# A change to a kernel

A Trainium2 kernel in raw Bass. Each change is traced through the code before it is run; then its result is given, and at the end why.

## The kernel

This version passes the check below. Parts that the changes do not touch are left out, as marked.

~~~python
import math
from contextlib import ExitStack
import concourse.bass as bass
from concourse import mybir
P = 128
BATCH, SEQ, DM = 2, 512, 256
TPB = SEQ // P
NT = BATCH * TPB
KD = DM // P
EPS = 1e-5
DI, DS, NH, HD, DCONV = 512, 128, 8, 64, 4
CD = DI + 2 * DS
CT = CD // P
IN_PROJ = DI + CD + NH
# ... lines 15 to 22 stand in the diff
YR, ER, NR = 4, 3, 4
DEPTH = 16
AIM = TOPK - DEPTH // 2
# ... lines 26 to 31 stand in the diff
F32 = mybir.dt.float32
BF16 = mybir.dt.bfloat16
I32 = mybir.dt.int32
U32 = mybir.dt.uint32
ALU = mybir.AluOpType
# ... lines 37 to 44 stand in the diff
    pass
def place(nc, ctx):
    def sb(name, shape, dt=F32):
        return ctx.enter_context(nc.sbuf_tensor(name, shape, dt))
    T = Tiles()
    T.x = sb("x", [P, NT, DM])
    T.xn = sb("xn", [P, NT, DM])
    T.xnT = sb("xnT", [P, BATCH, KD, SEQ])
    T.ln_st = sb("ln_st", [P, NT, 6])
    T.ln_mv = sb("ln_mv", [P, NT, 2])
    T.ln_ve = sb("ln_ve", [P, NT])
# ... lines 56 to 63 stand in the diff
    T.w_ra = sb("w_ra", [P, KD, NE + P])
    T.w1 = sb("w1", [P, KD, FF])
    T.b1l = sb("b1l", [P, FF])
    T.w2a = sb("w2a", [P, FT, DM + P])
    T.b2l = sb("b2l", [P, DM])
    T.ident = sb("ident", [P, P])
    T.ones = sb("ones", [P, P])
    T.upto = sb("upto", [P, P])
    T.after = sb("after", [P, P])
    T.half = sb("half", [P, NT])
    T.iota16 = sb("iota16", [P, DEPTH])
# ... lines 75 to 80 stand in the diff
    T.ps = ctx.enter_context(nc.psum_tensor("ps", [P, 8, 512], F32))
    return T
def start_up(nc, T, d):
    with ExitStack() as ctx:
        s_load = ctx.enter_context(nc.semaphore("s_load"))
        s_zero = ctx.enter_context(nc.semaphore("s_zero"))
        s_const = ctx.enter_context(nc.semaphore("s_const"))
        s_nw = ctx.enter_context(nc.semaphore("s_nw"))
        loads = [
# ... lines 90 to 99 left out
            (T.wq[:, :, :], d["wq"].rearrange("(k p) e -> p k e", p=P)),
            (T.wk[:, :, :], d["wk"].rearrange("(k p) e -> p k e", p=P)),
            (T.wv[:, :, :], d["wv"].rearrange("(k p) e -> p k e", p=P)),
# ... lines 103 to 108 stand in the diff
            def _(sp):
                for dst, src in loads:
                    sp.dma_start(dst, src).then_inc(s_load, 16)
                sp.wait_ge(s_load, 16 * len(loads))
            @block.gpsimd
            def _(pool):
                pool.memset(T.ident[:, :], 0.0).then_inc(s_zero, 1)
                pool.memset(T.ones[:, :], 1.0).then_inc(s_zero, 1)
                pool.memset(T.mask_b[:, :], 0.0).then_inc(s_zero, 1)
                pool.memset(T.ident_b[:, :], 0.0).then_inc(s_zero, 1)
                pool.memset(T.half[:, :], -0.5).then_inc(s_zero, 1)
                pool.memset(T.minus1[:, :], -1.0).then_inc(s_zero, 1)
                for e in range(DEPTH):
                    pool.memset(T.iota16[:, e:e + 1], float(e)).then_inc(s_zero, 1)
                pool.wait_ge(s_zero, 6 + DEPTH)
                pool.affine_select(out=T.ident[:, :], in_=T.ident[:, :], compare_op=ALU.not_equal, fill=1.0, base=0,
                                   pattern=[[-1, P]], channel_multiplier=1).then_inc(s_const, 1)
                pool.affine_select(out=T.ident_b[:, :], in_=T.ident_b[:, :], compare_op=ALU.not_equal, fill=1.0, base=0,
                                   pattern=[[-1, P]], channel_multiplier=1).then_inc(s_const, 1)
                pool.affine_select(out=T.upto[:, :], in_=T.ones[:, :], compare_op=ALU.is_ge, fill=0.0, base=0,
                                   pattern=[[1, P]], channel_multiplier=-1).then_inc(s_const, 1)
                pool.affine_select(out=T.after[:, :], in_=T.ones[:, :], compare_op=ALU.is_gt, fill=0.0, base=0,
                                   pattern=[[-1, P]], channel_multiplier=1).then_inc(s_const, 1)
                pool.affine_select(out=T.mask_b[:, :], in_=T.mask_b[:, :], compare_op=ALU.is_ge, fill=NEG, base=PRE,
# ... lines 133 to 143 stand in the diff
                dve.wait_ge(s_load, 16 * len(loads))
# ... lines 145 to 151 stand in the diff
                for sem in (s_load, s_zero, s_const, s_nw):
                    pool.sem_clear(sem)
class Norm:
    def __init__(self, nc, ctx, T, tag):
        def sem(name):
            return ctx.enter_context(nc.semaphore(f"{tag}_{name}"))
        self.T = T
        self.stat = sem("stat")
        self.mean = sem("mean")
        self.var_eps = sem("var_eps")
# ... lines 162 to 165 left out
    def vector(self, dve, b):
        T, lo, hi = self.T, b * TPB, (b + 1) * TPB
# ... lines 168 to 173 left out
        dve.tensor_scalar(T.ln_ve[:, lo:hi], T.ln_mv[:, lo:hi, 1], EPS, None, ALU.add).then_inc(self.var_eps, 1)
# ... lines 175 to 179 left out
        T, lo, hi = self.T, b * TPB, (b + 1) * TPB
        pool.wait_ge(self.var_eps, b + 1)
        pool.tensor_tensor(T.ln_r[:, lo:hi], T.ln_ve[:, lo:hi], T.half[:, lo:hi], ALU.pow).then_inc(self.rstd, 1)
    def tensor(self, pe, b):
        T = self.T
        for t in range(TPB):
            pe.wait_ge(self.normed, b * TPB + t + 1)
            for k in range(KD):
                last = pe.transpose(T.ps[:, k, t * P:(t + 1) * P], T.xn[:, b * TPB + t, k * P:(k + 1) * P],
                                    T.ident[:, :])
        last.then_inc(self.turned, 1)
    def scalar(self, act, b):
        T = self.T
        act.wait_ge(self.turned, b + 1)
        act.activation(T.xnT[:, b, :, :], T.ps[:, 0:KD, :], ACT.Copy).then_inc(self.ready, 1)
def mamba(nc, T):
    with ExitStack() as ctx:
        def sb(name, shape, dt=F32):
            return ctx.enter_context(nc.sbuf_tensor("m_" + name, shape, dt))
        def sem(name):
            return ctx.enter_context(nc.semaphore("m_" + name))
        ps = T.ps
        acc = sb("acc", [P, 2, SEQ])
        xcT = sb("xcT", [P, CT, SEQ])
        zs = sb("zs", [P, TPB, DI])
        NS = TPB * NH
        sm = sb("sm", [P, 12, NS])
        v, rl, na, u, s1, s2, s3, s4, dts, a, dw, _ = [sm[:, i, :] for i in range(12)]
# ... lines 208 to 221 left out
        sq = sb("sq", [P, DI])
        ygT = sb("ygT", [P, 2, ET, P])
        ssq = sb("ssq", [P, NT])
        msq = sb("msq", [P, NT])
        rr = sb("rr", [P, NT])
        norm = Norm(nc, ctx, T, "m_ln")
        s_xbc = sem("xbc")
        s_pre = sem("pre")
        s_cv = sem("cv")
        s_conv = sem("conv")
        s_silu = sem("silu")
# ... lines 233 to 262 left out
        s_x = sem("x")
        s_dve = sem("dve")
        block = ctx.enter_context(nc.Block())
# ... lines 266 to 271 left out
        def _(pe):
            for b in range(BATCH):
                xT = T.xnT[:, b, :, :]
                if b:
                    pe.wait_ge(s_x, b * TPB)
# ... lines 277 to 389 left out
        def _(pool):
            for b in range(BATCH):
                norm.gpsimd(pool, b)
                pool.wait_ge(s_ex, b + 1)
                pool.wait_ge(s_a, b + 1)
                pool.tensor_tensor(dw, ex[:, 1, :], dts, ALU.mult).then_inc(s_dw, 1)
                for c in range(TPB):
                    n, q = b * TPB + c, (b * TPB + c) % 2
                    if n >= 2:
                        pool.wait_ge(s_seg, n - 1)
                    pool.tensor_tensor(rhs_a[:, q, :, :], T.upto[:, :].unsqueeze(1).to_broadcast([P, NH, P]),
                                       per_head(a[:, c * NH:(c + 1) * NH], P), ALU.mult).then_inc(s_ra, 1)
                    pool.wait_ge(s_xh, n + 1)
                    if n >= 2:
                        pool.wait_ge(s_yg, n - 1)
                    pool.tensor_tensor(heads(xd[:, q, :]), heads(xh[:, q, :]), per_head(T.rows[:, R_D:R_D + NH]),
                                       ALU.mult).then_inc(s_xd, 1)
                    pool.wait_ge(s_dw, b + 1)
                    if c >= 2:
                        pool.wait_ge(s_stp, b * (TPB - 1) + c - 1)
                    elif b:
                        pool.wait_ge(s_stp, b * (TPB - 1))
                    pool.tensor_tensor(heads(xw[:, q, :]), heads(xh[:, q, :]), per_head(dw[:, c * NH:(c + 1) * NH]),
                                       ALU.mult).then_inc(s_xw, 1)
                    pool.wait_ge(s_msq, n + 1)
                    pool.tensor_tensor(rr[:, n:n + 1], msq[:, n:n + 1], T.half[:, 0:1], ALU.pow).then_inc(s_rr, 1)
# ... lines 416 to 418 left out
            def link(ins):
                done[0] += 1
                ins.then_inc(s_dve, 1)
                dve.wait_ge(s_dve, done[0])
# ... lines 423 to 508 left out
def ffn(nc, T, tag, out=None):
    with ExitStack() as ctx:
        def sb(name, shape, dt=F32):
            return ctx.enter_context(nc.sbuf_tensor(f"{tag}_{name}", shape, dt))
        def sem(name):
            return ctx.enter_context(nc.semaphore(f"{tag}_{name}"))
        ps = T.ps
        lg = sb("lg", [P, NT, NE])
        top = sb("top", [P, NT, NE])
# ... lines 518 to 534 left out
        xa = sb("xa", [P, 2, 3, DM])
        norm = Norm(nc, ctx, T, tag + "_ln")
# ... lines 537 to 543 left out
        s_h0 = sem("h0")
# ... lines 545 to 549 left out
        s_xa = sem("xa")
# ... lines 551 to 553 left out
        s_x = sem("x")
        s_out = sem("out")
        s_dve = sem("dve")
        block = ctx.enter_context(nc.Block())
# ... lines 558 to 620 left out
        def _(act):
            for b in range(BATCH):
                norm.scalar(act, b)
                for g in range(b * TPB, (b + 1) * TPB):
                    act.wait_ge(s_neg, g + 1)
                    act.activation(pr[:, g, :], lg[:, g, :], ACT.Exp, bias=neg[:, g:g + 1],
                                   accum_out=psum_[:, g:g + 1]).then_inc(s_pr, 1)
                    act.activation(pk[:, g, :], top[:, g, 0:2], ACT.Exp, bias=neg[:, g:g + 1]).then_inc(s_pr, 1)
                act.wait_ge(s_tmTp, (b + 1) * TPB)
                act.activation(tmT[:, :, :], ps[:, TP:TP + 2, :], ACT.Copy).then_inc(s_tmT, 1)
                if b:
                    act.wait_ge(s_dn, b * TPB)
                def gelu(f, s, ready, done):
                    i = b * FT + f
                    act.wait_ge(ready, i + 1)
                    act.activation(aT[:, s, f, :], ps[:, HB[f % 4], :], ACT.Gelu_apprx_tanh,
                                   bias=T.cols[:, C_B1 + f:C_B1 + f + 1]).then_inc(done, 1)
                for f in range(FT):
                    gelu(f, 0, s_h0, s_g0)
                    if f:
                        gelu(f - 1, 1, s_h1, s_g1)
                gelu(FT - 1, 1, s_h1, s_g1)
                for t in range(TPB):
                    g = b * TPB + t
                    act.wait_ge(s_t2p, g + 1)
                    act.activation(t2T[:, g % 2, :], ps[:, TP, 0:P], ACT.Copy).then_inc(s_t2T, 1)
        @block.gpsimd
        def _(pool):
            for b in range(BATCH):
                norm.gpsimd(pool, b)
        @block.vector
        def _(dve):
            done = [0]
            def link(ins):
                done[0] += 1
                ins.then_inc(s_dve, 1)
                dve.wait_ge(s_dve, done[0])
            for b in range(BATCH):
# ... lines 659 to 689 left out
                for t in range(TPB):
# ... lines 691 to 696 left out
                    dve.tensor_tensor(t2[:, q, 2, :], t2[:, q, 0, :], t2[:, q, 1, :], ALU.add).then_inc(s_t2, 1)
                    link(dve.scalar_tensor_tensor(xa[:, q, 0, :], ps[:, DN[0], 0:DM], w[:, g, 0:1], T.x[:, g, :],
                                                  ALU.mult, ALU.add))
                    dve.scalar_tensor_tensor(xa[:, q, 1, :], ps[:, DN[1], 0:DM], w[:, g, 1:2], xa[:, q, 0, :],
                                             ALU.mult, ALU.add).then_inc(s_xa, 1)
# ... lines 702 to 705 left out
                    dve.tensor_tensor(T.x[:, g, :], ps[:, L2, 0:DM], xa[:, q, 2, :], ALU.add).then_inc(s_x, 1)
            dve.wait_ge(s_x, NT)
        @block.sync
        def _(sp):
            if out is not None:
                for g in range(NT):
                    b, t = divmod(g, TPB)
                    sp.wait_ge(s_x, g + 1)
                    sp.dma_start(out[b, t * P:(t + 1) * P, :], T.x[:, g, :]).then_inc(s_out, 16)
                sp.wait_ge(s_out, 16 * NT)
def attention(nc, T):
    with ExitStack() as ctx:
        def sb(name, shape, dt=F32):
            return ctx.enter_context(nc.sbuf_tensor("a_" + name, shape, dt))
        def sem(name):
            return ctx.enter_context(nc.semaphore("a_" + name))
        ps = T.ps
        WMAX = SEQ + PRE
        ROUNDS = TOPK // 8
# ... lines 725 to 730 stand in the diff
        bqs = sb("bqs", [P, QT])
        gram = sb("gram", [P, QT, P])
        k_sum = sb("k_sum", [P, QT, HPT])
        mom1 = sb("mom1", [P, TPB, AH])
        mom2 = sb("mom2", [P, TPB, AH])
        sd = sb("sd", [P, TPB, AH])
        tmp = sb("tmp", [P, TPB, AH])
        shift = sb("shift", [P, TPB, AH])
# ... lines 739 to 747 stand in the diff
        junk = sb("junk", [P, 3, GH, WMAX], BF16)
        c0 = sb("c0", [P, 2, GH])
# ... lines 750 to 752 left out
        off0 = sb("off0", [P, 2, GH])
        move = sb("move", [P, 2, GH])
# ... lines 755 to 760 stand in the diff
        thr = sb("thr", [P, 2, GH])
        after = sb("after", [P, 2, GH])
        bad = sb("bad", [P, 2, GH + 1])
# ... lines 764 to 777 stand in the diff
        s_qkT = sem("qkT")
# ... lines 779 to 784 stand in the diff
        s_gm = sem("gm")
        s_qt = sem("qt")
        s_qtok = sem("qtok")
# ... lines 788 to 797 left out
        s_c2 = sem("c2")
        s_thr1 = sem("thr1")
        s_thr2 = sem("thr2")
        s_m16 = sem("m16")
# ... lines 802 to 804 left out
        s_sel = sem("sel")
# ... lines 806 to 809 left out
        s_tailT = sem("tailT")
        s_ohT = sem("ohT")
        s_back = sem("back")
        s_vt = sem("vt")
        s_pv = sem("pv")
        s_on = sem("on")
        s_oTp = sem("oTp")
        s_oT = sem("oT")
        s_f = sem("f")
        s_x = sem("x")
        s_dve = sem("dve")
        s_pool = sem("pool")
        s_gen = sem("gen")
# ... lines 823 to 829 stand in the diff
        GPT = AH // GH
        GPB = TPB * GPT
        NG = BATCH * GPB
        LAG = 4
        def place_of(g):
            half, j = divmod(g % GPB, GPB // 2)
            return g // GPB, ((1, 2), (3, 0))[half][j % 2], j // 2 * GH
        def width(g):
            return (place_of(g)[1] + 1) * P + PRE
# ... lines 839 to 845 left out
        def _(pe):
            def project(b):
                xT = T.xnT[:, b, :, :]
                norm.tensor(pe, b)
# ... lines 850 to 857 stand in the diff
                    last.then_inc(s_qk, 1)
                for t in range(TPB):
                    if t >= 2:
                        pe.wait_ge(s_vs, b * TPB + t - 1)
                    for k in range(KD):
                        last = pe.matmul(ps[:, VB[t % 2], 0:DM], xT[:, k, t * P:(t + 1) * P], T.wv[:, k, :],
# ... lines 864 to 869 stand in the diff
                    if j >= 2:
                        pe.wait_ge(s_ktok, n - 1)
                    for m in range(QT):
                        last = pe.transpose(ps[:, KTB[j % 2], m * P:(m + 1) * P], kT[:, m, j * P:(j + 1) * P],
# ... lines 874 to 879 stand in the diff
                        pe.matmul(ps[:, GB[0], m * P:(m + 1) * P], kt, kt, start=(j == 0), stop=(j == TPB - 1))
                    for j in range(TPB):
                        last = pe.matmul(ps[:, GB[1], m:m + 1], k_tok[:, j, m * P:(m + 1) * P], T.ones[:, 0:1],
# ... lines 883 to 888 stand in the diff
                        pe.wait_ge(s_qtok, n - 1)
                    for m in range(QT):
# ... lines 891 to 896 stand in the diff
                    for m in range(QT):
                        q = qT[:, m, t * P:(t + 1) * P]
                        pe.matmul(ps[:, QGB[0], m * P:(m + 1) * P], q, gram[:, m, :], start=True, stop=True)
                        last = pe.matmul(ps[:, QGB[1], m * HPT:(m + 1) * HPT], q, k_sum[:, m, :], start=True, stop=True)
                    last.then_inc(s_qg, 1)
# ... lines 902 to 921 stand in the diff
                last.then_inc(s_sc, 1)
            def turn_tails(g):
                pe.wait_ge(s_tail, g + 1)
                if g:
                    pe.wait_ge(s_ohT, g)
                pe.transpose(ps[0:TAIL, HT, P:2 * P], tail[:, g % 2, :], T.ident[:, :]).then_inc(s_tt, 1)
# ... lines 928 to 935 left out
            def values(g, u):
                b, t, h0 = place_of(g)
                i = g * GH + u
# ... lines 939 to 961 stand in the diff
                for k in range(KD):
                    last = pe.matmul(ps[:, FO[n % 2], 0:DM], oT[:, n % 2, k, :], T.wo[:, k, :], start=(k == 0),
                                     stop=(k == KD - 1))
                last.then_inc(s_f, 1)
            for b in range(BATCH):
# ... lines 967 to 987 left out
                pe.wait_ge(s_x, (b + 1) * TPB)
        @block.scalar
        def _(act):
            act.activation(bqs[:, :], T.cols[:, C_BQ:C_BQ + QT], ACT.Copy, scale=AD ** -0.5).then_inc(s_bqs, 1)
            act.wait_ge(s_bqs, 1)
            def project(b):
                norm.scalar(act, b)
                for i in range(2 * QT):
                    m = i % QT
                    act.wait_ge(s_qk, b * 2 * QT + i + 1)
                    if i >= QT:
                        ins = act.activation(qT[:, m, :], ps[:, QB[i % 4], :], ACT.Identity, bias=bqs[:, m:m + 1],
                                             scale=AD ** -0.5)
                    else:
                        ins = act.activation(kT[:, m, 0:SEQ], ps[:, QB[i % 4], :], ACT.Identity,
                                             bias=T.cols[:, C_BK + m:C_BK + m + 1])
                    ins.then_inc(s_qkT, 1)
# ... lines 1005 to 1018 stand in the diff
                if g >= 2:
                    act.wait_ge(used, g - 1)
                if g:
                    act.wait_ge(done, g * GH)
# ... lines 1023 to 1030 stand in the diff
                    act.wait_ge(s_tp, (g - ER + 1) * GH)
                for u in range(GH):
# ... lines 1033 to 1053 stand in the diff
                               ACT.Copy).then_inc(s_oT, 1)
            for b in range(BATCH):
# ... lines 1056 to 1061 stand in the diff
                        count(k, 0, thr0[:, t, h0:h0 + GH], c0, s_c0, s_thr1)
                    if mine(b, k - 1):
# ... lines 1064 to 1077 left out
        def _(pool):
            done = [0]
            def link(ins):
                done[0] += 1
                ins.then_inc(s_pool, 1)
                pool.wait_ge(s_pool, done[0])
            pool.tensor_copy(kT[:, :, SEQ:WMAX], T.pre_k[:, :, :]).then_inc(s_one, 1)
            pool.memset(v[:, :, :, AD:AD + 1], 1.0).then_inc(s_one, 1)
            pool.memset(v[:, :, :, AD + 1:VW], 0.0).then_inc(s_one, 1)
            pool.memset(v_tail[:, :, :, :], 0.0).then_inc(s_one, 1)
            pool.wait_ge(s_one, 4)
            def first_thresholds(b):
                pool.wait_ge(s_mom, (b + 1) * TPB)
                if b:
                    pool.wait_ge(s_y, b * GPB * GH)
                    pool.wait_ge(s_c0, b * GPB * GH)
# ... lines 1094 to 1101 left out
                pool.tensor_tensor(shift[:, :, :], sd[:, :, :], mom1[:, :, :], ALU.subtract).then_inc(s_thr0, 1)
# ... lines 1103 to 1111 left out
            def secant(g):
# ... lines 1113 to 1125 left out
                if g >= 2:
                    pool.wait_ge(s_c2, (g - 1) * GH)
                    pool.wait_ge(s_m16, (g - 1) * GH)
                pool.tensor_tensor(thr2[:, q, :], thr1[:, q, :], step, ALU.subtract).then_inc(s_thr2, 1)
# ... lines 1130 to 1156 left out
        def _(dve):
            done = [0]
            def link(ins):
                done[0] += 1
# ... lines 1161 to 1180 stand in the diff
            def take_scores(g):
                b, t, h0 = place_of(g)
                dve.wait_ge(s_thr0, b + 1)
                if g >= YR:
                    dve.wait_ge(s_E, (g - YR + 1) * GH)
                    dve.wait_ge(s_c2, (g - YR + 1) * GH)
                    dve.wait_ge(s_nmax, g - YR + 1)
                    dve.wait_ge(s_sel, (g - YR + 1) * GH)
                for u in range(GH):
                    i = g * GH + u
                    dve.wait_ge(s_sc, i + 1)
                    dve.tensor_scalar(y[:, g % YR, u, 0:width(g)], wide(i)[:, 0:width(g)],
                                      shift[:, t, h0 + u:h0 + u + 1], None, ALU.add, ALU.max,
                                      accum_out=ymax[:, g % YR, u:u + 1]).then_inc(s_y, 1)
            def largest_below(g):
# ... lines 1196 to 1199 left out
                if g:
                    dve.wait_ge(s_m16, g * GH)
                for stage in range(4):
                    for u in range(GH):
# ... lines 1204 to 1213 left out
                        else:
                            dve.max(m16[:, q, u, 8:16], z).then_inc(s_m16, 1)
            def find_rank(g):
                t, q = place_of(g)[1], g % 2
                dve.wait_ge(s_m16, (g + 1) * GH)
                dve.wait_ge(s_c2, (g + 1) * GH)
# ... lines 1220 to 1222 left out
                for n, out in enumerate((thr, after)):
                    for u in range(GH):
                        ins = dve.scalar_tensor_tensor(picked[:, n, u, :], rank[:, t, :], c2[:, q, u:u + 1],
                                                       m16[:, q, u, n:n + DEPTH - 1], ALU.is_equal, ALU.mult,
                                                       accum_out=out[:, q, u:u + 1])
                link(ins)
                dve.scalar_tensor_tensor(bad[:, q, 0:GH], after[:, q, :], 0.0, thr[:, q, :], ALU.max, ALU.is_ge,
                                         accum_out=bad[:, q, GH:GH + 1]).then_inc(s_rank, 1)
            def general(g, u):
# ... lines 1232 to 1247 left out
                dve.sem_clear(s_gen)
            def probabilities(g):
# ... lines 1250 to 1260 left out
                for u in range(GH):
                    dve.scalar_tensor_tensor(E[:, g % ER, u, 0:wd], y[:, g % YR, u, 0:wd], thr[:, q, u:u + 1],
                                             E[:, g % ER, u, 0:wd], ALU.is_ge, ALU.mult).then_inc(s_sel, 1)
            def take_tail(g):
                t = place_of(g)[1]
                dve.wait_ge(s_sel, (g + 1) * GH)
                if g >= 2:
                    dve.wait_ge(s_tt, g - 1)
# ... lines 1269 to 1286 stand in the diff
                for t in range(TPB if b == 0 else 0):
                    link(dve.tensor_scalar(rank[:, t, :], T.iota16[:, 0:DEPTH - 1], 2.0,
                                           float((t + 1) * P + PRE - 2 * (TOPK - 1)), ALU.mult, ALU.add))
                for t in range(TPB):
                    dve.wait_ge(s_v, b * TPB + t + 1)
                    dve.tensor_tensor(v[:, t, :, 0:AD], ps[:, VB[t % 2], 0:DM].rearrange("p (h d) -> p h d", h=AH),
                                      T.rows[:, R_BV:R_BV + DM].rearrange("p (h d) -> p h d", h=AH),
                                      ALU.add).then_inc(s_vs, 1)
# ... lines 1295 to 1311 left out
            dve.wait_ge(s_x, NT)
        @block.sync
        def _(sp):
            sp.wait_ge(s_one, 4)
            for b in range(BATCH):
                if b:
                    sp.wait_ge(s_ht, b * GPB)
                sp.wait_ge(s_vs, (b + 1) * TPB)
                for u in range(GH):
                    rows = slice(u * PRE, (u + 1) * PRE)
                    sp.dma_start(v_tail[rows, 0:TPB - 1, u:AH:GH, :], v[0:PRE, 1:TPB, u:AH:GH, :]).then_inc(s_vt, 16)
                sp.dma_start(v_tail[:, TPB - 1, :, :], T.pre_v).then_inc(s_vt, 16)
            sp.wait_ge(s_vt, 16 * BATCH * (GH + 1))
# ... lines 1325 to 1332 stand in the diff
        ffn(nc, T, "f1")
        attention(nc, T)
        ffn(nc, T, "f2", out)
def prefix_values(pv):
    import numpy as np
    p = np.zeros((GH, PRE, AH // GH, GH, SLOT), pv.dtype)
    for u in range(GH):
# ... lines 1340 to 1345 stand in the diff
        lo, hi = -8.0, 8.0
        for _ in range(60):
# ... lines 1348 to 1362 left out
def kernel(**inputs):
    import numpy as np
    import concourse.bacc as bacc
    from concourse.bass_utils import run_bass_kernel_spmd
# ... lines 1367 to 1378 stand in the diff
                                bq, bk], axis=1),
        "rows": np.concatenate([a["attn_a_dt_bias"], a["attn_a_A_log"], a["attn_a_D"], a["ffn_br"], a["ffn_b2"],
# ... lines 1381 to 1383 left out
        "w_ra": np.concatenate([a["ffn_Wr"], a["ffn_A1"].reshape(NE * RK, DM).T], axis=1),
        "w1": a["ffn_W1"],
# ... lines 1386 to 1399 stand in the diff
        v = np.ascontiguousarray(v)
        arrays[f"in_{name}"] = v
# ... lines 1402 to 1406 left out
~~~

## The check

Each version is built for the chip and then run in the instruction-level simulator with its race detector on. The run must end, and the outputs must be finite and agree with the reference within bounds. A version can fail by a data race, a semaphore race, a deadlock, NaN or inf, wrong values, a read of memory that it has not written, or a refusal by the build. The simulator fills memory that was never written with NaN and refuses most reads of bytes that still belong to an earlier tile.

## Change 1, to the kernel above

~~~diff
--- before.py
+++ after.py
@@ -15,8 +15,8 @@
 ET = DI // P
 AH, AD, PRE, TOPK = 16, 16, 4, 64
 SLOT = 32
-QT = AH * SLOT // P
-HPT = P // SLOT
+QT = AH * AD // P
+HPT = P // AD
 SENT = -3.0e38
 NEG = -1.0e30
 GH = 4
@@ -26,6 +26,9 @@
 FAR = (DEPTH - 1.5) ** 2
 SHIFT = 5.0
 DIAG = P + PRE
+PARTS = 3
+K_PART, Q_PART = (0, 0, 0, 1, 1, 1, 2, 2), (0, 1, 2, 0, 1, 2, 0, 1)
+BLK = 2 * AD
 NE, RK, FF = 8, 16, 1024
 FT = FF // P
 LORA = 2.0
@@ -37,8 +40,8 @@
 ACT = mybir.ActivationFunctionType
 AX_X = mybir.AxisListType.X
 RADD = bass.bass_isa.ReduceOp.add
-C_CW, C_CB, C_NW, C_B1, C_BQ, C_BK = 0, 24, 30, 34, 42, 46
-NCOL = 50
+C_CW, C_CB, C_NW, C_B1, C_BQ, C_BK = 0, 24, 30, 34, 42, 44
+NCOL = 46
 R_DTB, R_AL, R_D, R_BR, R_B2, R_BV, R_BO = 0, 8, 16, 24, 32, 288, 544
 NROW = 800
 class Tiles:
@@ -56,8 +59,8 @@
     T.ln_r = sb("ln_r", [P, NT])
     T.cols = sb("cols", [P, NCOL])
     T.rows = sb("rows", [P, NROW])
-    T.wq = sb("wq", [P, KD, AH * SLOT])
-    T.wk = sb("wk", [P, KD, AH * SLOT])
+    T.wq = sb("wq", [P, KD, DM])
+    T.wk = sb("wk", [P, KD, DM])
     T.wv = sb("wv", [P, KD, DM])
     T.wo = sb("wo", [P, KD, DM])
     T.pre_k = sb("pre_k", [P, QT, PRE])
@@ -75,6 +78,7 @@
     T.iota8 = T.iota16[:, 0:NE]
     T.minus1 = sb("minus1", [P, GH])
     T.blocks = sb("blocks", [P, P])
+    T.pairs = sb("pairs", [P, 2, 2, PARTS, P], BF16)
     T.tab = sb("tab", [P, TPB, 4])
     T.ident_b = sb("ident_b", [P, P], BF16)
     T.mask_b = sb("mask_b", [P, DIAG], BF16)
@@ -103,6 +107,7 @@
             (T.wo[:, :, :], d["wo"].rearrange("(k p) e -> p k e", p=P)),
             (T.pre_k[:, :, :], d["pre_k"]),
             (T.tab[:, :, :], d["tab"]),
+            (T.pairs32[:, :], d["pairs"]),
         ]
         with nc.Block() as block:
             @block.sync
@@ -133,11 +138,11 @@
                                    pattern=[[-1, DIAG]], channel_multiplier=1).then_inc(s_const, 1)
                 blocks = T.blocks[:, :].rearrange("p (a c) -> p a c", a=HPT)
                 pool.affine_select(out=blocks, in_=T.ones[:, :].rearrange("p (a c) -> p a c", a=HPT),
-                                   compare_op=ALU.is_ge, fill=0.0, base=0, pattern=[[-SLOT, HPT], [0, SLOT]],
+                                   compare_op=ALU.is_ge, fill=0.0, base=0, pattern=[[-AD, HPT], [0, AD]],
                                    channel_multiplier=1).then_inc(s_const, 1)
                 pool.wait_ge(s_const, 6)
-                pool.affine_select(out=blocks, in_=blocks, compare_op=ALU.is_ge, fill=0.0, base=SLOT - 1,
-                                   pattern=[[SLOT, HPT], [0, SLOT]], channel_multiplier=-1).then_inc(s_const, 1)
+                pool.affine_select(out=blocks, in_=blocks, compare_op=ALU.is_ge, fill=0.0, base=AD - 1,
+                                   pattern=[[AD, HPT], [0, AD]], channel_multiplier=-1).then_inc(s_const, 1)
                 pool.wait_ge(s_const, 7)
             @block.vector
             def _(dve):
@@ -145,7 +150,9 @@
                 for e in range(ET):
                     dve.tensor_scalar(T.w_out[:, e, :], T.w_out[:, e, :], T.cols[:, C_NW + e:C_NW + e + 1], None,
                                       ALU.mult).then_inc(s_nw, 1)
-                dve.wait_ge(s_nw, ET)
+                dve.tensor_copy(T.pairs[:, :, :, :, :].rearrange("p a b c d -> p (a b c d)"),
+                                T.pairs32[:, :]).then_inc(s_nw, 1)
+                dve.wait_ge(s_nw, ET + 1)
         with nc.Block() as block:
             @block.gpsimd
             def _(pool):
@@ -725,6 +732,8 @@
         VW = SLOT
         TAIL = GH * PRE
         qT = sb("qT", [P, QT, SEQ])
+        kS = sb("kS", [P, AH, WMAX], BF16)
+        qS = sb("qS", [P, AH, SEQ], BF16)
         kT = sb("kT", [P, QT, WMAX])
         v = sb("v", [P, TPB, AH, VW])
         v_tail = sb("v_tail", [TAIL, TPB, AH, VW])
@@ -739,9 +748,9 @@
         thr0 = sb("thr0", [P, TPB, AH])
         gain = sb("gain", [P, TPB, AH])
         y = sb("y", [P, YR, GH, WMAX])
-        k_tok = y[:, 0, :, 0:SEQ]
-        q_tok = y[:, 1, 0:2, 0:SEQ]
-        prod = y[:, 1, 2, 0:SEQ]
+        k_tok = y[:, 0, :, 0:DM]
+        q_tok = y[:, 1, 0:2, 0:DM]
+        prod = y[:, 1, 2, 0:DM]
         E = sb("E", [P, ER, GH, WMAX])
         ymax = sb("ymax", [P, YR, GH])
         nmax = sb("nmax", [P, NR, GH])
@@ -755,6 +764,8 @@
         thr1 = sb("thr1", [P, 2, GH])
         thr2 = sb("thr2", [P, 2, GH])
         below = sb("below", [P, GH, WMAX])
+        k_parts, q_parts = junk[:, :, 0:QT, :], junk[:, :, QT:2 * QT, 0:SEQ]
+        k_rest, q_rest = below[:, 0:QT, :], below[:, QT:2 * QT, 0:SEQ]
         m16 = sb("m16", [P, 2, GH, DEPTH])
         rank = sb("rank", [P, TPB, DEPTH - 1])
         picked = sb("picked", [P, 2, GH, DEPTH - 1])
@@ -764,14 +775,12 @@
         flags = sb("flags", [P, 2, GH + 1])
         left = sb("left", [P, WMAX])
         m8 = sb("m8", [P, ROUNDS, 8])
-        prT = sb("prT", [P, 2, SEQ])
         tail = sb("tail", [P, 2, TAIL])
-        tailT = sb("tailT", [TAIL, P])
-        ohT = sb("ohT", [P, P])
         rinv = sb("rinv", [P, 2, GH])
-        o = sb("o", [P, TPB, DM])
-        oT = sb("oT", [P, 2, KD, P])
-        xa = sb("xa", [P, DM])
+        prT = T.xnT
+        o = T.xn
+        oT = qT[:, :, 0:DM].rearrange("p a (k t) -> p a k t", k=KD)
+        xa, ohT, tailT = qT[:, 0, DM:2 * DM], qT[:, 1, DM:DM + P], qT[0:TAIL, 1, DM + P:DM + 2 * P]
         norm = Norm(nc, ctx, T, "a_ln")
         s_bqs = sem("bqs")
         s_qk = sem("qk")
@@ -779,6 +788,13 @@
         s_v = sem("v")
         s_vs = sem("vs")
         s_one = sem("one")
+        s_p1 = sem("p1")
+        s_rest = sem("rest")
+        s_p2 = sem("p2")
+        s_p3 = sem("p3")
+        s_unit = sem("unit")
+        s_kS = sem("kS")
+        s_qS = sem("qS")
         s_kt = sem("kt")
         s_ktok = sem("ktok")
         s_gram = sem("gram")
@@ -823,7 +839,7 @@
         s_ht = sem("ht")
         s_low = sem("low")
         block = ctx.enter_context(nc.Block())
-        QB, VB = (2, 3, 4, 5), (6, 7)
+        QB, VB, PB = (2, 3, 4, 5), (6, 7), (0, 1)
         KTB, GB, QTB, QGB = (2, 3), (4, 5), (2, 3), (6, 7)
         SC, TB, HT, OB = (2, 4), (6, 7), 1, 0
         FB, FO = (2, 3), (4, 5)
@@ -850,8 +866,6 @@
                 pe.wait_ge(norm.ready, b + 1)
                 for i in range(2 * QT):
                     wt, m = (T.wk, T.wq)[i // QT], i % QT
-                    if i >= 4:
-                        pe.wait_ge(s_qkT, b * 2 * QT + i - 3)
                     for k in range(KD):
                         last = pe.matmul(ps[:, QB[i % 4], :], wt[:, k, m * P:(m + 1) * P], xT[:, k, :], start=(k == 0),
                                          stop=(k == KD - 1))
@@ -864,6 +878,12 @@
                                          start=(k == 0), stop=(k == KD - 1))
                     last.then_inc(s_v, 1)
                 pe.wait_ge(s_qkT, (b + 1) * 2 * QT)
+            def stack(parts, which, h, out, cols):
+                m, r = h // HPT, h % HPT // 2 * BLK
+                for i in range(PARTS):
+                    last = pe.matmul(out, T.pairs[r:r + BLK, which, h % 2, i, :], parts[r:r + BLK, i, m, cols],
+                                     start=(i == 0), stop=(i == PARTS - 1))
+                last.then_inc(s_unit, 1)
             def moments(b):
                 for j in range(TPB):
                     n = b * TPB + j
@@ -874,6 +894,11 @@
                                             T.ident[:, :])
                     last.then_inc(s_kt, 1)
                 pe.wait_ge(s_ktok, (b + 1) * TPB)
+                if b == 0:
+                    pe.wait_ge(s_one, 4)
+                    pe.wait_ge(s_p3, 1)
+                    for h in range(AH):
+                        stack(k_parts, 0, h, ps[:, KTB[0], h * PRE:(h + 1) * PRE], slice(SEQ, WMAX))
                 for m in range(QT):
                     for j in range(TPB):
                         kt = k_tok[:, j, m * P:(m + 1) * P]
@@ -883,6 +908,8 @@
                                          start=(j == 0), stop=(j == TPB - 1))
                 last.then_inc(s_gram, 1)
                 pe.wait_ge(s_vs, (b + 1) * TPB)
+                if b == 0:
+                    pe.wait_ge(s_kS, 1)
                 for t in range(TPB):
                     n = b * TPB + t
                     if t >= 2:
@@ -891,6 +918,13 @@
                         last = pe.transpose(ps[:, QTB[t % 2], m * P:(m + 1) * P], qT[:, m, t * P:(t + 1) * P],
                                             T.ident[:, :])
                     last.then_inc(s_qt, 1)
+                    for h in range(t * GH, (t + 1) * GH):
+                        for which, (parts, read) in enumerate(((k_parts, s_kS), (q_parts, s_qS))):
+                            if h == 0:
+                                pe.wait_ge(s_p3, 2 * b + which + 1)
+                            else:
+                                pe.wait_ge(read, b * AH + h + (which == 0))
+                            stack(parts, which, h, ps[:, PB[which], :], slice(0, SEQ))
                     pe.wait_ge(s_gm, b + 1)
                     if t:
                         pe.wait_ge(s_mom, n)
@@ -902,20 +936,21 @@
                 pe.wait_ge(s_mom, (b + 1) * TPB)
                 pe.wait_ge(s_one, 4)
                 pe.wait_ge(s_vt, 16 * (b + 1) * (GH + 1))
+                pe.wait_ge(s_kS, (b + 1) * AH + 1)
+                pe.wait_ge(s_qS, (b + 1) * AH)
             def scores(g, u):
                 b, t, h0 = place_of(g)
                 i, h = g * GH + u, h0 + u
                 if i >= 2:
                     pe.wait_ge(s_y, i - 1)
-                m, r = h // HPT, SLOT * (h % HPT)
-                q = qT[r:r + AD, m, t * P:(t + 1) * P]
+                q = qS[:, h, t * P:(t + 1) * P]
                 out = wide(i)
                 lo, top = t * P, min(width(g), SEQ)
-                pe.matmul(out[:, 0:top], q, kT[r:r + AD, m, 0:top], start=True, stop=False, skip_group_check=True)
+                pe.matmul(out[:, 0:top], q, kS[:, h, 0:top], start=True, stop=False, skip_group_check=True)
                 last = pe.matmul(out[:, lo:top], T.ident_b[:, :], T.mask_b[:, 0:top - lo], start=False, stop=True,
                                  skip_group_check=True)
                 if width(g) > SEQ:
-                    pe.matmul(out[:, SEQ:WMAX], q, kT[r:r + AD, m, SEQ:WMAX], start=True, stop=False,
+                    pe.matmul(out[:, SEQ:WMAX], q, kS[:, h, SEQ:WMAX], start=True, stop=False,
                               skip_group_check=True)
                     last = pe.matmul(out[:, SEQ:WMAX], T.ident_b[:, :], T.mask_b[:, P:DIAG], start=False, stop=True,
                                      skip_group_check=True)
@@ -939,23 +974,23 @@
                 pe.wait_ge(s_pT, i + 1)
                 for j in range(t + 1):
                     last = pe.matmul(ps[u * SLOT:(u + 1) * SLOT, HT, 0:P], v[:, j, h0 + u, :],
-                                     prT[:, i % 2, j * P:(j + 1) * P], start=(j == 0), stop=False,
+                                     prT[:, b, i % 2, j * P:(j + 1) * P], start=(j == 0), stop=False,
                                      skip_group_check=True)
                 last.then_inc(s_pv, 1)
                 if u == GH - 1:
-                    pe.matmul(ps[:, HT, 0:P], v_tail[:, t, h0:h0 + GH, :].rearrange("p h c -> p (h c)"), tailT[:, :],
+                    pe.matmul(ps[:, HT, 0:P], v_tail[:, t, h0:h0 + GH, :].rearrange("p h c -> p (h c)"), tailT,
                               start=False, stop=True, skip_group_check=True).then_inc(s_ht, 1)
             def turn_back(g):
                 pe.wait_ge(s_ohT, g + 1)
                 if g:
                     pe.wait_ge(s_on, g)
-                pe.transpose(ps[:, OB, 0:P], ohT[:, :], T.ident[:, :]).then_inc(s_back, 1)
+                pe.transpose(ps[:, OB, 0:P], ohT, T.ident[:, :]).then_inc(s_back, 1)
             def finish(n):
                 pe.wait_ge(s_on, (n // TPB + 1) * GPB)
                 if n % TPB >= 2:
                     pe.wait_ge(s_x, n - 1)
                 for k in range(KD):
-                    last = pe.transpose(ps[:, FB[n % 2], k * P:(k + 1) * P], o[:, n % TPB, k * P:(k + 1) * P],
+                    last = pe.transpose(ps[:, FB[n % 2], k * P:(k + 1) * P], o[:, n, k * P:(k + 1) * P],
                                         T.ident[:, :])
                 last.then_inc(s_oTp, 1)
                 pe.wait_ge(s_oT, n + 1)
@@ -1005,14 +1040,30 @@
             def moments(b):
                 if b:
                     act.wait_ge(s_sel, b * GPB * GH)
+                    act.wait_ge(s_c2, b * GPB * GH)
+                else:
+                    act.wait_ge(s_one, 4)
+                act.wait_ge(s_qkT, (b + 1) * 2 * QT)
+                for x, parts in (kT, k_parts), (qT, q_parts):
+                    act.activation(parts[:, 0, :, :], x[:, :, :], ACT.Copy).then_inc(s_p1, 1)
+                for n, (rest, parts) in enumerate(((k_rest, k_parts), (q_rest, q_parts))):
+                    act.wait_ge(s_rest, 2 * b + n + 1)
+                    act.activation(parts[:, 1, :, :], rest, ACT.Copy).then_inc(s_p2, 1)
                 for j in range(TPB):
                     act.wait_ge(s_kt, b * TPB + j + 1)
-                    act.activation(k_tok[:, j, :], ps[:, KTB[j % 2], :], ACT.Copy).then_inc(s_ktok, 1)
+                    act.activation(k_tok[:, j, :], ps[:, KTB[j % 2], 0:DM], ACT.Copy).then_inc(s_ktok, 1)
+                if b == 0:
+                    act.wait_ge(s_unit, AH)
+                    act.activation(kS[:, :, SEQ:WMAX], ps[:, KTB[0], 0:AH * PRE].rearrange("p (h c) -> p h c", h=AH),
+                                   ACT.Copy).then_inc(s_kS, 1)
                 for t in range(TPB):
                     act.wait_ge(s_qt, b * TPB + t + 1)
                     if t >= 2:
                         act.wait_ge(s_mom, b * TPB + t - 1)
-                    act.activation(q_tok[:, t % 2, :], ps[:, QTB[t % 2], :], ACT.Copy).then_inc(s_qtok, 1)
+                    act.activation(q_tok[:, t % 2, :], ps[:, QTB[t % 2], 0:DM], ACT.Copy).then_inc(s_qtok, 1)
+                    for h in range(t * GH, (t + 1) * GH):
+                        act.wait_ge(s_unit, AH + 2 * (b * AH + h) + 1)
+                        act.activation(kS[:, h, 0:SEQ], ps[:, PB[0], :], ACT.Copy).then_inc(s_kS, 1)
                 act.wait_ge(s_var, b + 1)
                 act.activation(tmp[:, :, :], sd[:, :, :], ACT.Sqrt).then_inc(s_sd, 1)
             def count(g, n, bias, out, done, used):
@@ -1023,8 +1074,8 @@
                 for u in range(GH):
                     if done is s_c0:
                         act.wait_ge(s_y, g * GH + u + 1)
-                    act.activation(junk[:, n, u, 0:width(g)], y[:, g % YR, u, 0:width(g)], ACT.Sign, bias=bias[:, u:u + 1],
-                                   scale=-1.0, accum_out=out[:, g % 2, u:u + 1]).then_inc(done, 1)
+                    act.activation(junk[:, n, u, 0:width(g)], y[:, g % YR, u, 0:width(g)], ACT.Sign,
+                                   bias=bias[:, u:u + 1], scale=-1.0, accum_out=out[:, g % 2, u:u + 1]).then_inc(done, 1)
             def exponents(g):
                 act.wait_ge(s_nmax, g + 1)
                 if g >= ER:
@@ -1033,21 +1084,21 @@
                     act.activation(E[:, g % ER, u, 0:width(g)], y[:, g % YR, u, 0:width(g)], ACT.Exp,
                                    bias=nmax[:, g % NR, u:u + 1]).then_inc(s_E, 1)
             def turn(g):
-                t = place_of(g)[1]
+                b, t, _ = place_of(g)
                 act.wait_ge(s_tt, g + 1)
-                act.activation(tailT[:, :], ps[0:TAIL, HT, P:2 * P], ACT.Copy).then_inc(s_tailT, 1)
+                act.activation(tailT, ps[0:TAIL, HT, P:2 * P], ACT.Copy).then_inc(s_tailT, 1)
                 for u in range(GH):
                     i = g * GH + u
                     act.wait_ge(s_tp, i + 1)
                     if i >= 2:
                         act.wait_ge(s_pv, i - 1)
-                    act.activation(prT[:, i % 2, 0:(t + 1) * P], ps[:, TB[i % 2], 0:(t + 1) * P],
+                    act.activation(prT[:, b, i % 2, 0:(t + 1) * P], ps[:, TB[i % 2], 0:(t + 1) * P],
                                    ACT.Copy).then_inc(s_pT, 1)
             def take_heads(g):
                 act.wait_ge(s_ht, g + 1)
                 if g:
                     act.wait_ge(s_back, g)
-                act.activation(ohT[:, :], ps[:, HT, 0:P], ACT.Copy).then_inc(s_ohT, 1)
+                act.activation(ohT, ps[:, HT, 0:P], ACT.Copy).then_inc(s_ohT, 1)
             def turn_out(n):
                 act.wait_ge(s_oTp, n + 1)
                 act.activation(oT[:, n % 2, :, :], ps[:, FB[n % 2], 0:DM].rearrange("p (k t) -> p k t", k=KD),
@@ -1056,6 +1107,7 @@
                 project(b)
                 moments(b)
                 act.wait_ge(s_thr0, b + 1)
+                act.wait_ge(s_unit, AH + 2 * (b + 1) * AH)
                 for k in steps(b):
                     if mine(b, k):
                         _, t, h0 = place_of(k)
@@ -1161,20 +1213,31 @@
                 ins.then_inc(s_dve, 1)
                 dve.wait_ge(s_dve, done[0])
             def moments(b):
+                if b:
+                    dve.wait_ge(s_m16, b * GPB * GH)
+                for n, (x, parts, rest) in enumerate(((kT, k_parts, k_rest), (qT, q_parts, q_rest))):
+                    dve.wait_ge(s_p1, 2 * b + n + 1)
+                    dve.tensor_tensor(rest, x[:, :, :], parts[:, 0, :, :], ALU.subtract).then_inc(s_rest, 1)
+                for n, (parts, rest) in enumerate(((k_parts, k_rest), (q_parts, q_rest))):
+                    dve.wait_ge(s_p2, 2 * b + n + 1)
+                    dve.tensor_tensor(parts[:, 2, :, :], rest, parts[:, 1, :, :], ALU.subtract).then_inc(s_p3, 1)
                 dve.wait_ge(s_gram, b + 1)
-                dve.tensor_tensor(gram[:, :, :], ps[:, GB[0], :].rearrange("p (m c) -> p m c", m=QT),
+                dve.tensor_tensor(gram[:, :, :], ps[:, GB[0], 0:DM].rearrange("p (m c) -> p m c", m=QT),
                                   T.blocks[:, :].unsqueeze(1).to_broadcast([P, QT, P]), ALU.mult)
                 dve.tensor_tensor(k_sum[:, :, :], ps[:, GB[1], 0:QT].unsqueeze(2).to_broadcast([P, QT, HPT]),
-                                  T.blocks[:, 0:P:SLOT].unsqueeze(1).to_broadcast([P, QT, HPT]),
+                                  T.blocks[:, 0:P:AD].unsqueeze(1).to_broadcast([P, QT, HPT]),
                                   ALU.mult).then_inc(s_gm, 1)
                 if b:
                     dve.wait_ge(s_thr0, b)
                 for t in range(TPB):
                     n = b * TPB + t
+                    for h in range(t * GH, (t + 1) * GH):
+                        dve.wait_ge(s_unit, AH + 2 * (b * AH + h + 1))
+                        dve.tensor_copy(qS[:, h, :], ps[:, PB[1], :]).then_inc(s_qS, 1)
                     dve.wait_ge(s_qg, n + 1)
                     dve.wait_ge(s_qtok, n + 1)
                     dve.tensor_scalar(mom1[:, t, :], ps[:, QGB[1], 0:AH], 1.0 / SEQ, None, ALU.mult)
-                    link(dve.scalar_tensor_tensor(prod[:, :], ps[:, QGB[0], :], 1.0 / SEQ, q_tok[:, t % 2, :],
+                    link(dve.scalar_tensor_tensor(prod[:, :], ps[:, QGB[0], 0:DM], 1.0 / SEQ, q_tok[:, t % 2, :],
                                                   ALU.mult, ALU.mult))
                     dve.tensor_reduce(mom2[:, t, :], prod[:, :].rearrange("p (h c) -> p h c", h=AH), AX_X,
                                       ALU.add).then_inc(s_mom, 1)
@@ -1269,18 +1332,18 @@
                 dve.tensor_copy(tail[:, g % 2, :].rearrange("p (h c) -> p h c", h=GH),
                                 E[:, g % ER, :, (t + 1) * P:(t + 1) * P + PRE]).then_inc(s_tail, 1)
             def normalise(g):
-                _, t, h0 = place_of(g)
+                b, t, h0 = place_of(g)
                 dve.wait_ge(s_back, g + 1)
                 ov = ps[:, OB, 0:P].rearrange("p (h d) -> p h d", h=GH)
                 link(dve.reciprocal(rinv[:, g % 2, :], ov[:, :, AD]))
-                dve.tensor_tensor(o[:, t, h0 * AD:(h0 + GH) * AD].rearrange("p (h d) -> p h d", h=GH), ov[:, :, 0:AD],
+                dve.tensor_tensor(o[:, b * TPB + t, h0 * AD:(h0 + GH) * AD].rearrange("p (h d) -> p h d", h=GH), ov[:, :, 0:AD],
                                   rinv[:, g % 2, :].unsqueeze(2).to_broadcast([P, GH, AD]), ALU.mult).then_inc(s_on, 1)
             def residual(n):
                 if n:
                     dve.wait_ge(s_x, n)
-                link(dve.tensor_tensor(xa[:, :], T.x[:, n, :], T.rows[:, R_BO:R_BO + DM], ALU.add))
+                link(dve.tensor_tensor(xa, T.x[:, n, :], T.rows[:, R_BO:R_BO + DM], ALU.add))
                 dve.wait_ge(s_f, n + 1)
-                dve.tensor_tensor(T.x[:, n, :], ps[:, FO[n % 2], 0:DM], xa[:, :], ALU.add).then_inc(s_x, 1)
+                dve.tensor_tensor(T.x[:, n, :], ps[:, FO[n % 2], 0:DM], xa, ALU.add).then_inc(s_x, 1)
             for b in range(BATCH):
                 norm.vector(dve, b)
                 dve.wait_ge(s_one, 4)
@@ -1325,8 +1388,10 @@
 def hybrid_layer(nc, d, out):
     with ExitStack() as ctx:
         T = place(nc, ctx)
-        with nc.sbuf_tensor("w_in", [P, KD, IN_PROJ], F32) as w_in, nc.sbuf_tensor("w_out", [P, ET, DM], F32) as w_out:
-            T.w_in, T.w_out = w_in, w_out
+        with ExitStack() as early:
+            T.w_in = early.enter_context(nc.sbuf_tensor("w_in", [P, KD, IN_PROJ], F32))
+            T.w_out = early.enter_context(nc.sbuf_tensor("w_out", [P, ET, DM], F32))
+            T.pairs32 = early.enter_context(nc.sbuf_tensor("pairs32", [P, 4 * PARTS * P], F32))
             T.pre_v = d["pre_v"]
             start_up(nc, T, d)
             mamba(nc, T)
@@ -1340,6 +1405,15 @@
         p[u, :, :, u, :AD] = pv.reshape(PRE, AH // GH, GH, AD)[:, :, u]
         p[u, :, :, u, AD] = 1
     return p.reshape(GH * PRE, AH, SLOT)
+def pair_selector():
+    import numpy as np
+    sel = np.zeros((P // BLK, 2, AD, 2, 2, PARTS, len(K_PART), AD), np.float32)
+    for which, order in enumerate((K_PART, Q_PART)):
+        for slot, part in enumerate(order):
+            for c in range(AD):
+                for odd in range(2):
+                    sel[:, odd, c, which, odd, part, slot, c] = 1
+    return sel.reshape(P, 4 * PARTS * P)
 def threshold_table():
     import numpy as np
     def quantile(share):
@@ -1367,12 +1441,8 @@
     a = {k[3:]: np.asarray(v) for k, v in inputs.items()}
     def columns(v):
         return v.reshape(-1, P).T
-    def slots(w):
-        p = np.zeros((w.shape[0], AH, SLOT), w.dtype)
-        p[:, :, :AD] = w.reshape(w.shape[0], AH, AD)
-        return p.reshape(w.shape[0], AH * SLOT)
     cw = a["attn_a_conv_w"].reshape(CT, P, DCONV).transpose(1, 0, 2).reshape(P, CT * DCONV)
-    bq, bk = (columns(slots(a[f"attn_b_{n}"][None])[0]) for n in ("bq", "bk"))
+    bq, bk = (columns(a[f"attn_b_{n}"]) for n in ("bq", "bk"))
     host = {
         "x": a["attn_a_u"],
         "cols": np.concatenate([cw, columns(a["attn_a_conv_b"]), columns(a["attn_a_norm_w"]), columns(a["ffn_b1"]),
@@ -1386,14 +1456,15 @@
         "b1l": a["ffn_B1"].transpose(0, 2, 1).reshape(NE * RK, FF),
         "w2a": np.concatenate([a["ffn_W2"], a["ffn_A2"].reshape(NE * RK, FF).T], axis=1),
         "b2l": a["ffn_B2"].transpose(0, 2, 1).reshape(NE * RK, DM),
-        "wq": slots(a["attn_b_Wq"]),
-        "wk": slots(a["attn_b_Wk"]),
+        "wq": a["attn_b_Wq"],
+        "wk": a["attn_b_Wk"],
         "wv": a["attn_b_Wv"],
         "wo": a["attn_b_Wo"],
-        "pre_k": slots(a["attn_b_pk"][0]).T.reshape(QT, P, PRE).transpose(1, 0, 2),
+        "pre_k": a["attn_b_pk"][0].T.reshape(QT, P, PRE).transpose(1, 0, 2),
         "pre_v": prefix_values(a["attn_b_pv"][0]),
     }
     host["tab"] = threshold_table()
+    host["pairs"] = pair_selector()
     nc = bacc.Bacc("TRN2", target_bir_lowering=False, num_devices=1)
     arrays, d = {}, {}
     for name, v in host.items():
~~~

### Trace

1. The diff in order.
- Constants: QT = 16·16/128 = 2 and HPT = 8 (were 4 and 4). PARTS, K_PART, Q_PART and BLK = 32 are new. C_BK is 44 and NCOL 46.
- place: wq and wk narrow to 256 columns; bf16 `pairs` is added.
- start_up: `pairs32` is loaded and cast; `blocks` uses steps of 16.
- attention buffers: kS and qS are added. k_parts/q_parts lie in junk and k_rest/q_rest in below. prT, o, oT, xa, ohT and tailT become views of xnT, xn and qT.
- Semaphores p1, rest, p2, p3, unit, kS, qS; PB = banks 0, 1.
- PE: one wait removed, `stack` added, scores read kS/qS.
- ACT and DVE moments: splits and copies added.
- Host: selector added, slot padding removed.

2. Host layout. The columns are 24 + 6 + 4 + 8 + 2 + 2 = 46, matching offsets 42 and 44. pre_k is 256×4, reshaped to [128, 2, 4], which matches T.pre_k. Head h sits at m = h//8, partitions (h%8)·16 onward.

The selector has shape 4·2·16 = 128 rows by 2·2·3·8·16 = 1536 columns; pairs32 is [P, 4·3·128] = 1536. With r = (h%8)//2·32 and parity h%2, the three matmuls put part order[slot] of channel c at row slot·16+c. For h = 13: m = 1, r = 64, odd = 1, so rows 80..95, which is head 5 of the second tile. Eight slots fill 128 rows, and the dot product gives every part product except part 2 with part 2, a negligible term. Each output sums one nonzero bf16 value with zeros, so the bf16 copy is exact.

3. pairs: the DVE waits for all loads, casts pairs32, then `dve.wait_ge(s_nw, ET + 1)`; e = 0..3 gives 4 and the cast the fifth. The bytes are written before the next block.

4. Does it fit? Printed T buffers: x, xn, xnT 24576; ln 320; cols 184; rows 3200; four weights 8192; pre_k 32; w_ra 1088; w1 8192; b1l 4096; w2a 12288; b2l 1024; four squares 2048; half, iota16, minus1 112; blocks 512; pairs 3072; tab 64; ident_b and mask_b 520. Sum 69520.

Attention: qT 4096, kT 4128, kS 16512, qS 16384, v and v_tail 16384, bqs/gram/k_sum 1096, seven statistics 1792, y 33024, E 24768, ymax/nmax 128, junk 12384, c0/off0/move/thr1/thr2 160, below 8256, m16 512, rank 240, picked 480, thr/after/bad/flags 144, left 2064, m8 256, tail/rinv 160. Sum 142968. Together 212488 bytes.

Lines 750 to 752 are left out; three buffers of c0's size would take 96. Rounding each buffer to 32 bytes adds about 150. The sum fits narrowly, if those lines are small. During mamba, growth is 6144 + 3072 − 4096 − 32 = 5088, with a total that cannot be formed.

5. Removed wait `if i >= 4`: the loop now has i = 0..3 over four banks, so the guard could never fire. act waits s_qk 1..4, then 5..8, and s_qkT rises by 4 per batch, matching `(b + 1) * 2 * QT`.

6. The split chain. ACT writes part 0 of k, q (s_p1 1, 2); DVE waits and writes rest (s_rest 1, 2); ACT writes part 1 (s_p2 1, 2); DVE writes part 2 (s_p3 1, 2). Batch 1 uses 3 and 4. Is kT's prefix ready? ACT waits s_one 4 in batch 0.

Does DVE block before PE supplies gram? PE needs s_ktok 4, which ACT gives after s_p2; DVE gives s_p3 before its s_gram wait. No cycle.

7. Stacking counts. The prefix makes s_unit 16; ACT copies from bank 2 and sets s_kS 1. At t = 0, h = 0, PE waits s_p3 1 then 2; s_unit reaches 17, then 18. ACT waits 17 and DVE 18. At h = 1, k needs s_kS 2 and q needs s_qS 1: exactly the two h = 0 copies. In the middle, b = 0, h = 8 (t = 2): ACT first waits s_mom 1, already sent; k needs s_kS 9, q s_qS 8. Last, b = 1, h = 15: k needs 32 and q 31; the final s_unit is 16 + 64 = 80, equal to ACT's `AH + 2 * (b + 1) * AH`. PE ends on s_kS 33 and s_qS 32. The counts close and each semaphore has one incrementing engine.

8. Banks 0 and 1 hold the norm transposes first. `pe.wait_ge(norm.ready, b + 1)` follows ACT's read of both, so h = 0 writes freely. In bank 2, PE waits s_ktok 4 before the prefix and s_kS 1 before the q transposes.

Do consecutive PE writes in the prefix clash? h = 1 uses rows 0..31 and h = 2 rows 32..63, both into bank 2, four columns each, without a wait. The Trainium skill's PSUM page warns of row tiles of one mode writing one bank together. MATMULs start and complete in program order, yet streams may overlap, so program order does not close this. It is a real chip hazard; whether the race detector models two writes of one engine this way is not shown. The main stacks write each bank for one head, with one r, and a copy wait separates heads.

9. Reuse of junk and below. ACT in batch 1 waits s_c2 16 groups·4, and only then writes parts; before the first count, ACT's s_unit wait covers all PE readers, and those readers waited on s_p3. DVE waits s_m16 before rest; its last use precedes s_p3, after ACT's read at s_p2. Other users of junk in left-out lines cannot be seen.

10. Views of qT: oT takes columns 0..255 of both halves, xa 256..511 of half 0, ohT 256..383 and tailT 384..511 of half 1; disjoint. First writes follow s_tt, s_ht, s_oTp or s_f, all behind PE's qT readers. DVE's own read ended before s_rest. In batch 1 the projection follows `pe.wait_ge(s_x, (b + 1) * TPB)`, past every reader of the views.

prT uses xnT[:, b], written after s_tp, past the V matmuls. o uses xn[:, n], eight tiles; batch 1's norm writes tiles 4..7 while batch 0's o is in 0..3.

11. Operands: scores multiply bf16 by bf16 with K = 128, and the mask matmul is bf16 as well. Stack operands start at 0, 32, 64 or 96. gram and k_sum cover 256 and 16 columns, matching mom1 and mom2.

12. Weighing: no certain fault was found. The possible ones are the row-tile writes in the prefix loop (a bank conflict, B) and space (H), with about 300 bytes spare on the printed sum. The riskiest new access is junk holding the parts while counts later overwrite it; `act.wait_ge(s_unit, AH + 2 * (b + 1) * AH)` closes it. The forecast is a pass.

Verdict before the run: it passes the check (chance of passing: 69 in 100).

### Result

The version failed with a data race.

~~~text
PsumBankConflict: PSUM bank conflict (core 0): PE WRITE(ps) and the earlier PE WRITE(ps) both use PSUM bank 2, partitions 0-31, and nothing orders them: the earlier instruction is PE instruction #576 and engine PE is only synchronized with PE instructions through #570. PSUM collision: two Tensor Engine matmuls from different row tiles (stationary operands at SBUF partitions 0 and 32, tiling mode 32x128) write the same PSUM bank quadrant (partitions 0-127 and 0-127) without ordering. The PE array runs different row tiles of one tiling mode concurrently; on trn2 this is NRT error 1004 (PSUM_COLLISION) at 4 or more fp32 columns per matmul and silently wrong sums at 1-2 columns.
Prior Instruction I-2201 :  PE Matmult out=[dt.float32@ps_set+1028:[[4096, 128], [1, 4]]] in=[dt.bfloat16@a_junk_set+4640:[[6192, 32], [1, 4]], dt.bfloat16@pairs_set+640:[[1536, 32], [1, 128]]] start_tensor_calc=False stop_tensor_calc=True tile_size=(32, 128) tile_position=(0, 0)  update:S[a_unit]++1
Current Instruction I-2202 :  PE Matmult out=[dt.float32@ps_set+1032:[[4096, 128], [1, 4]]] in=[dt.bfloat16@a_junk_set+198656:[[6192, 32], [1, 4]], dt.bfloat16@pairs_set+49152:[[1536, 32], [1, 128]]] start_tensor_calc=True stop_tensor_calc=False tile_size=(32, 128) tile_position=(32, 0) 
~~~

## Trying a fix

Step 8 found it: I-2201 is the last matmul of h = 1 (column 4 of bank 2, tile position 0), I-2202 the first of h = 2 (column 8, tile position 32). PE must wait on `s_unit` at each change of row tile.

~~~diff
--- before.py
+++ after.py
@@ -899,4 +899,6 @@
                     pe.wait_ge(s_p3, 1)
                     for h in range(AH):
+                        if h and h % 2 == 0:
+                            pe.wait_ge(s_unit, h)
                         stack(k_parts, 0, h, ps[:, KTB[0], h * PRE:(h + 1) * PRE], slice(SEQ, WMAX))
                 for m in range(QT):
~~~

Row tiles change only at even h, 7 to 8 included. Before such an h, exactly h stacks have incremented `s_unit`, so the wait for h covers every earlier write to bank 2 and cannot deadlock. Later increments come from PE after the wait, and no count or byte changes. The main stacks are already separated by the copy waits. The remaining risk is a second fault in left-out lines, such as another use of `junk`, or tight space; a pass is likely. Chance of passing: 85 in 100.

The patched version stopped with an error in the simulator.

~~~text
RuntimeError: Attempt to wait on semaphore #145 f2_x but uncleared and last updated by m_o
~~~

### A second try, on top of the first

The run shows the bank 2 conflict gone; a fault that it hid now shows. `f2_x` received number 145, last updated by `m_o` and not cleared. Only `start_up` is printed with clears, so later blocks likely live on unused numbers. Change 1 adds seven semaphores to `attention`, and the pool likely wraps into mamba's released ones before `ffn` named f2 is done; `f2_out` and `f2_dve`, created after `f2_x`, are likely hit too. Clearing mamba's would touch semaphores declared in left-out lines. Increments of one engine can share a counter instead: ACT's p1, p2 and kS on `s_bqs`, DVE's rest, p3 and qS on `s_gm`, PE's gram on `s_kt`. Only `s_unit` stays new, and `s_gram` goes.

~~~diff
--- before.py
+++ after.py
@@ -789,14 +789,7 @@
         s_vs = sem("vs")
         s_one = sem("one")
-        s_p1 = sem("p1")
-        s_rest = sem("rest")
-        s_p2 = sem("p2")
-        s_p3 = sem("p3")
         s_unit = sem("unit")
-        s_kS = sem("kS")
-        s_qS = sem("qS")
         s_kt = sem("kt")
         s_ktok = sem("ktok")
-        s_gram = sem("gram")
         s_gm = sem("gm")
         s_qt = sem("qt")
@@ -840,4 +833,5 @@
         s_low = sem("low")
         block = ctx.enter_context(nc.Block())
+        PER = AH + 5
         QB, VB, PB = (2, 3, 4, 5), (6, 7), (0, 1)
         KTB, GB, QTB, QGB = (2, 3), (4, 5), (2, 3), (6, 7)
@@ -897,5 +891,5 @@
                 if b == 0:
                     pe.wait_ge(s_one, 4)
-                    pe.wait_ge(s_p3, 1)
+                    pe.wait_ge(s_gm, 3)
                     for h in range(AH):
                         if h and h % 2 == 0:
@@ -909,8 +903,8 @@
                         last = pe.matmul(ps[:, GB[1], m:m + 1], k_tok[:, j, m * P:(m + 1) * P], T.ones[:, 0:1],
                                          start=(j == 0), stop=(j == TPB - 1))
-                last.then_inc(s_gram, 1)
+                last.then_inc(s_kt, 1)
                 pe.wait_ge(s_vs, (b + 1) * TPB)
                 if b == 0:
-                    pe.wait_ge(s_kS, 1)
+                    pe.wait_ge(s_bqs, 6)
                 for t in range(TPB):
                     n = b * TPB + t
@@ -922,11 +916,12 @@
                     last.then_inc(s_qt, 1)
                     for h in range(t * GH, (t + 1) * GH):
-                        for which, (parts, read) in enumerate(((k_parts, s_kS), (q_parts, s_qS))):
+                        for which, (parts, read, past) in enumerate(((k_parts, s_bqs, PER * b + 6 - b),
+                                                                     (q_parts, s_gm, PER * b + 5))):
                             if h == 0:
-                                pe.wait_ge(s_p3, 2 * b + which + 1)
+                                pe.wait_ge(s_gm, PER * b + which + 3)
                             else:
-                                pe.wait_ge(read, b * AH + h + (which == 0))
+                                pe.wait_ge(read, past + h)
                             stack(parts, which, h, ps[:, PB[which], :], slice(0, SEQ))
-                    pe.wait_ge(s_gm, b + 1)
+                    pe.wait_ge(s_gm, PER * b + 5)
                     if t:
                         pe.wait_ge(s_mom, n)
@@ -939,6 +934,6 @@
                 pe.wait_ge(s_one, 4)
                 pe.wait_ge(s_vt, 16 * (b + 1) * (GH + 1))
-                pe.wait_ge(s_kS, (b + 1) * AH + 1)
-                pe.wait_ge(s_qS, (b + 1) * AH)
+                pe.wait_ge(s_bqs, PER * (b + 1) + 1 - b)
+                pe.wait_ge(s_gm, PER * (b + 1))
             def scores(g, u):
                 b, t, h0 = place_of(g)
@@ -1048,15 +1043,15 @@
                 act.wait_ge(s_qkT, (b + 1) * 2 * QT)
                 for x, parts in (kT, k_parts), (qT, q_parts):
-                    act.activation(parts[:, 0, :, :], x[:, :, :], ACT.Copy).then_inc(s_p1, 1)
+                    act.activation(parts[:, 0, :, :], x[:, :, :], ACT.Copy).then_inc(s_bqs, 1)
                 for n, (rest, parts) in enumerate(((k_rest, k_parts), (q_rest, q_parts))):
-                    act.wait_ge(s_rest, 2 * b + n + 1)
-                    act.activation(parts[:, 1, :, :], rest, ACT.Copy).then_inc(s_p2, 1)
+                    act.wait_ge(s_gm, PER * b + n + 1)
+                    act.activation(parts[:, 1, :, :], rest, ACT.Copy).then_inc(s_bqs, 1)
                 for j in range(TPB):
-                    act.wait_ge(s_kt, b * TPB + j + 1)
+                    act.wait_ge(s_kt, b * (TPB + 1) + j + 1)
                     act.activation(k_tok[:, j, :], ps[:, KTB[j % 2], 0:DM], ACT.Copy).then_inc(s_ktok, 1)
                 if b == 0:
                     act.wait_ge(s_unit, AH)
                     act.activation(kS[:, :, SEQ:WMAX], ps[:, KTB[0], 0:AH * PRE].rearrange("p (h c) -> p h c", h=AH),
-                                   ACT.Copy).then_inc(s_kS, 1)
+                                   ACT.Copy).then_inc(s_bqs, 1)
                 for t in range(TPB):
                     act.wait_ge(s_qt, b * TPB + t + 1)
@@ -1066,5 +1061,5 @@
                     for h in range(t * GH, (t + 1) * GH):
                         act.wait_ge(s_unit, AH + 2 * (b * AH + h) + 1)
-                        act.activation(kS[:, h, 0:SEQ], ps[:, PB[0], :], ACT.Copy).then_inc(s_kS, 1)
+                        act.activation(kS[:, h, 0:SEQ], ps[:, PB[0], :], ACT.Copy).then_inc(s_bqs, 1)
                 act.wait_ge(s_var, b + 1)
                 act.activation(tmp[:, :, :], sd[:, :, :], ACT.Sqrt).then_inc(s_sd, 1)
@@ -1219,10 +1214,10 @@
                     dve.wait_ge(s_m16, b * GPB * GH)
                 for n, (x, parts, rest) in enumerate(((kT, k_parts, k_rest), (qT, q_parts, q_rest))):
-                    dve.wait_ge(s_p1, 2 * b + n + 1)
-                    dve.tensor_tensor(rest, x[:, :, :], parts[:, 0, :, :], ALU.subtract).then_inc(s_rest, 1)
+                    dve.wait_ge(s_bqs, PER * b + n + 2)
+                    dve.tensor_tensor(rest, x[:, :, :], parts[:, 0, :, :], ALU.subtract).then_inc(s_gm, 1)
                 for n, (parts, rest) in enumerate(((k_parts, k_rest), (q_parts, q_rest))):
-                    dve.wait_ge(s_p2, 2 * b + n + 1)
-                    dve.tensor_tensor(parts[:, 2, :, :], rest, parts[:, 1, :, :], ALU.subtract).then_inc(s_p3, 1)
-                dve.wait_ge(s_gram, b + 1)
+                    dve.wait_ge(s_bqs, PER * b + n + 4)
+                    dve.tensor_tensor(parts[:, 2, :, :], rest, parts[:, 1, :, :], ALU.subtract).then_inc(s_gm, 1)
+                dve.wait_ge(s_kt, (b + 1) * (TPB + 1))
                 dve.tensor_tensor(gram[:, :, :], ps[:, GB[0], 0:DM].rearrange("p (m c) -> p m c", m=QT),
                                   T.blocks[:, :].unsqueeze(1).to_broadcast([P, QT, P]), ALU.mult)
@@ -1236,5 +1231,5 @@
                     for h in range(t * GH, (t + 1) * GH):
                         dve.wait_ge(s_unit, AH + 2 * (b * AH + h + 1))
-                        dve.tensor_copy(qS[:, h, :], ps[:, PB[1], :]).then_inc(s_qS, 1)
+                        dve.tensor_copy(qS[:, h, :], ps[:, PB[1], :]).then_inc(s_gm, 1)
                     dve.wait_ge(s_qg, n + 1)
                     dve.wait_ge(s_qtok, n + 1)
~~~

The number of semaphores returns to that of the passing kernel, so no number should come round uncleared. The counts close: `s_gm` rises by 2 + 2 + 1 + 16 = 21 per batch; `s_bqs` ends batch 0 at 22 and batch 1 at 42; `s_kt` rises by 5. Each counter keeps one incrementing engine, so later increments follow the counted ones. The risk is a miscount, a left-out wait on `s_gm`, `s_kt` or `s_gram`, or wrong values after the stopping point; a pass remains likely. Chance of passing: 82 in 100.

The patched version passed the check.

The runs confirm both faults gone in the simulator; the patched version was not run on a chip. The prefix waits cure the conflict and give up overlap only where the row tile changes. Shared counters keep the old order. The account of number reuse guesses at left-out lines. "Only `start_up` is printed with clears" is false: `general` has `dve.sem_clear(s_gen)`. Mamba's semaphores likely still need clearing, or a later addition can wrap again.

## Why change 1 failed

It measures error 1004 from 4 fp32 columns per matmul, the width of each write here. Before the change there was no prefix stack, and the score matmuls of different heads in one bank were separated by the wait on `s_y`.

The second rule is that a semaphore number handed out again must not still hold its old count, since that count can satisfy a new wait too early.

The trace in hindsight. Step 8 found the exact pair: "h = 1 uses rows 0..31 and h = 2 rows 32..63, both into bank 2, four columns each, without a wait." It called this a real chip hazard, then left it open because it was "not shown" whether the race detector models two writes of one engine. That doubt did not support a pass: the PSUM page measures this very case as an error.

Step 12 then said "no certain fault was found" and ranked the conflict as merely possible. The prefix loop has no wait inside it, so the row tile changes unordered at every even h after 0, the return to row 0 at h = 8 included.

The trace also listed seven new semaphores in step 1 without asking whether the semaphore numbers would suffice. The second run stopped on a reused number, a fault that the first one hid. The counts in step 7 close, but closed counts say nothing of the value that a reused number starts with.

Space, the other fault that the trace named, did not occur: the patched version keeps the same buffers and passes. Two smaller slips did no harm. Step 4's mamba growth leaves out the 16 bytes that `cols` loses, so it is 5072, not 5088. Step 10 puts the first write of xa behind s_f, but `residual` writes xa before `dve.wait_ge(s_f, n + 1)`; what keeps it behind PE's qT readers is the DVE's earlier `dve.wait_ge(s_qg, n + 1)` in `moments`.

To carry over. When it adds semaphores, check also that any number handed out again has been cleared.
